# A change to a kernel

A Trainium2 kernel in raw Bass. Each change is traced through the code before it is run; then its result is given, and at the end why.

## The inputs

From the reference program:

~~~python
kernel_name = 'mk_gnn_resnorm_d2_gnn_r32_7e04f8'
~~~

The reference program's inputs, by name, type and shape:

~~~text
x: float32 [3125, 128]
src: int32 [53125]
dst: int32 [53125]
edge_attr_64: float32 [53125, 64]
L0_gnn_Wq: float32 [128, 128]
L0_gnn_bq: float32 [128]
L0_gnn_Wk: float32 [128, 128]
L0_gnn_bk: float32 [128]
L0_gnn_Wv: float32 [128, 128]
L0_gnn_bv: float32 [128]
L0_gnn_Wo: float32 [128, 128]
L0_gnn_bo: float32 [128]
L0_gnn_g1: float32 [128]
L0_gnn_b1: float32 [128]
L0_gnn_g2: float32 [128]
L0_gnn_b2: float32 [128]
L0_gnn_W1: float32 [128, 512]
L0_gnn_bf1: float32 [512]
L0_gnn_W2: float32 [512, 128]
L0_gnn_bf2: float32 [128]
L1_gnn_Wq: float32 [128, 128]
L1_gnn_bq: float32 [128]
L1_gnn_Wk: float32 [128, 128]
L1_gnn_bk: float32 [128]
L1_gnn_Wv: float32 [128, 128]
L1_gnn_bv: float32 [128]
L1_gnn_We: float32 [64, 128]
L1_gnn_Wskip: float32 [128, 128]
L1_gnn_bskip: float32 [128]
L1_gnn_g1: float32 [128]
L1_gnn_b1: float32 [128]
L1_gnn_g2: float32 [128]
L1_gnn_b2: float32 [128]
L1_gnn_Wf1: float32 [128, 512]
L1_gnn_bf1: float32 [512]
L1_gnn_Wf2: float32 [512, 128]
L1_gnn_bf2: float32 [128]
~~~

## The kernel

This version passes the check below. Parts that the changes do not touch are left out, as marked.

~~~python
from contextlib import ExitStack
import concourse.bass as bass
from concourse import mybir
F32 = mybir.dt.float32
BF16 = mybir.dt.bfloat16
I32 = mybir.dt.int32
U32 = mybir.dt.uint32
U8 = mybir.dt.uint8
ACT = mybir.ActivationFunctionType
ALU = mybir.AluOpType
AX = mybir.AxisListType
ENG = mybir.EngineType
ds = bass.ds
P = 128
N = 3125
E = 53125
D = 128
H = 8
C = D // H
FF = 512
ED = 64
NB = 26
NP = NB * P
J = 16
G = 26
T = J * G
EP = T * P
CH = G * P
TK = 4
TP = T // TK
BW = 10 * D
BIG = 3e38
START = 32
EPS = 1e-5
SLOTS = 3
ROW = 2 * (J + 1)
def build(nc, a, out):
    kv_table = nc.dram_tensor("kv_table", (NP, 2 * D), F32, kind="Internal").ap()
    rel_dram = nc.dram_tensor("rel_dram", (G, J * P), BF16, kind="Internal").ap()
    block_dram = nc.dram_tensor("block_dram", (G, J), I32, kind="Internal").ap()
    gate_dram = nc.dram_tensor("gate_dram", (G, ROW), F32, kind="Internal").ap()
    edge_gates = nc.dram_tensor("edge_gates", (J, 4, CH), U8, kind="Internal").ap()
    with ExitStack() as ctx:
        def sb(name, shape, dt=F32):
            return ctx.enter_context(nc.sbuf_tensor(name, shape, dt))
        def sem(name):
            return ctx.enter_context(nc.semaphore(name))
        X = sb("X", [P, NP])
        Y = sb("Y", [P, NP])
        QT = sb("QT", [P, NP + P])
        AGG = sb("AGG", [P, NP + P])
        KV = sb("KV", [P, SLOTS, J, 2 * D])
        OHT = sb("OHT", [P, 2, 2, 8 * P])
        OH = sb("OH", [P, J * P])
        REL = sb("REL", [P, J * P], BF16)
        PR = sb("PR", [P, 2, 512])
        EA = sb("EA", [2 * ED, J // 2 * P])
        GATES = sb("GATES", [P, 4 * CH + 4], U8)
        FIRST, SAMER, LOOP1 = [GATES[:, n * CH:(n + 1) * CH] for n in range(3)]
        SAME = GATES[:, 3 * CH:4 * CH + 4]
        GA = sb("GA", [P, SLOTS, P + 1], BF16)
        GF = sb("GF", [P, SLOTS, P], BF16)
# ... lines 63 to 67 left out
        iota_row = sb("iota_row", [P, P])
# ... lines 69 to 77 left out
        BIAS = sb("BIAS", [3, BW], BF16)
# ... lines 79 to 87 left out
        GB = sb("GB", [P, 4, D])
        MEAN = sb("MEAN", [P, NB])
        RS = sb("RS", [P, NB])
        SD = sb("SD", [P, NB])
        BN = sb("BN", [P, NB, 6])
        TMP = sb("TMP", [P, 768])
        Ls = sb("Ls", [P, P])
        FW = sb("FW", [P, P])
        MX = sb("MX", [P, P])
        DS = sb("DS", [P, P + 1])
        PT = sb("PT", [P, P + 1])
        PM = sb("PM", [P, P])
        SUG = sb("SUG", [P, P + 32])
        SU, gain = SUG[:, 0:P], SUG[:, P + 31:P + 32]
        ZB = sb("ZB", [P, P])
        AL = sb("AL", [P, P])
# ... lines 104 to 111 left out
        RCD = sb("RCD", [P, J])
        RCS = sb("RCS", [P, SLOTS, J])
        PC = sb("PC", [P, 4])
        PS = [ctx.enter_context(nc.psum_tensor(f"PS{b}", [P, 512], F32)) for b in range(8)]
# ... lines 116 to 125 left out
        bias_lo = Y[0:3, 512:960].bitcast(BF16)
        bias_rest = Y[0:3, 960:960 + 896]
        dst_edge = OHT[:, 1, 1, 0:T].bitcast(I32)
        prep = kv_flat[:, 2 * J * 2 * D:3 * J * 2 * D]
        dst_first = prep[:, 0:T].bitcast(I32)
        dstC = prep[0:TP, 512:1026].bitcast(I32)
        srcC = prep[0:TP, 1026:1538].bitcast(I32)
        relC = prep[0:TP, 1538:1794].bitcast(BF16)
        blkC = prep[0:TP, 1794:1798].bitcast(I32)
        firstC, samerC, loopC, sameC = [prep[0:TP, 1798 + n * P:1798 + (n + 1) * P].bitcast(U8) for n in range(4)]
        countC = prep[0:TP, 2310:2822]
        passC = prep[0:TP, 2822:2826]
        seen_rows, pass_rows, own_seen = [prep[0:TP, 2832 + n * 420:2832 + n * 420 + T + 1] for n in range(3)]
        seenC = prep[0:TP, 4092:4096]
        own_tiles = Y[0:TP, 0:T]
        count_rows, same_rows = PS[4][0:TP, 0:T], PS[5][0:TP, 0:T]
        last_dst = Y[0:G, 1900:1916].bitcast(I32)
        prev_dst = Y[0:G, 1916:1932].bitcast(I32)
        same_tile = Y[0:G, 1932:1948]
        gate_rows = Y[0:G, 1948:1948 + ROW]
        tiles = lambda x: x.rearrange("p (k e) -> p k e", k=TK)
        slots = lambda x: x.rearrange("p (h j) -> p h j", j=J + 1)
        max_col, sum_col = max_before[:, 31:32], sum_before[:, 31:32]
        gain_at_d = PS[6][:, P:P + J]
        logits_t, alpha_t = PS[6][:, 0:P], PS[7][:, 0:P]
        S = {n: sem(n) for n in """x_loaded x2_loaded dst_loaded dste_loaded gates_in first_weights weights_loaded
            rel_stored block_loaded gate_stored edges_stored edges_loaded
            rel_loaded gate_loaded out_stored""".split()}
        counts = """we_zeroed consts_made rel_made gate_made prep_step kv_copied kv_free gates_made loops_step seen_step
            pool_go sp_go stat_step moment_step var_ready sd_ready rs_ready
            xn_ready tp_ready ht_ready proj_ready q_made x_kept
            ln_affine ln_last att_ready res_ready hidden_ready gelu_ready ffn_ready ffn_added
            shift_made out_made out2_made bias_made bias_step warmed x_summed x_shifted x_out batch_step
            oht_ready oht2_step oht2_ready qe_ready prod_done e_ready e_used l_ready lt_ready
            fwd_done bwd_done max_turned carry_row max_kept max_back shift_done d_ready exp_ready
            gain_done weight_done sum_done total_done sums_turned zrow_done sums_kept sums_back zin_done z_done inv_done
            alpha_done rc_done rcd_done at_ready rce_ready rcs_ready oh_ready pv_ready agg_ready
            pc_ready act_col count_turned ga_ready
            """.split()
        S.update((n, sem(n)) for n in counts)
        def values(row, at, n, engine, most):
            return nc.values_load_multi_w_load_instructions(row[0:1, ds(at, n)], engines=(engine,), min_val=0, max_val=most,
                                                               skip_runtime_bounds_check_because="they come from dst, which holds indices of nodes")[1]
        def pipelined(eng, *stages, slots=2, unroll=4):
            top = max(ahead for f, ahead in stages)
            def step(n, first, k):
                for f, ahead in stages:
                    if first is None or 0 <= first + ahead < NB:
                        f(n + ahead, (k + ahead) % slots)
            for n in range(-top, 0):
                step(n, n, n)
            trips = (NB - top) // unroll
            with eng.Fori(0, trips) as i:
# ... lines 179 to 182 left out
        def blocks(eng, f, first=0, end=NB, unroll=4):
            trips = (end - first) // unroll
            with eng.Fori(0, trips) as i:
                for k in range(unroll):
                    f(i * unroll + (first + k), (first + k) % 2)
            for n in range(first + unroll * trips, end):
                f(n, n % 2)
        def done(name, n):
            return S[name], n + START
        def rounds(f, eng):
            f(0, 0, soft=False, sums=False)
            f(1, 1, sums=False)
            with eng.Fori(0, 7) as i:
                for k in range(3):
                    f(i * 3 + (2 + k), 2 + k, i)
            f(23, 23)
            f(24, 24)
            f(25, 25, more=False)
            f(26, 26, logits=False, more=False)
            f(27, 27, logits=False, soft=False, more=False)
# ... lines 203 to 209 left out
            def __init__(self, eng, name):
                self.eng, self.s, self.n = eng, S[name], 0
            def run(self, ins):
                ins.then_inc(self.s, 1)
                self.n += 1
                self.eng.wait_ge(self.s, self.n + START)
        block = ctx.enter_context(nc.Block())
        @block.sync
        def _(sp):
# ... lines 219 to 226 left out
            sp.dma_start(dst_edge, a["dst_edge"]).then_inc(S["dste_loaded"], 16)
            sp.dma_start(dst_first, row(a["dst_first"]).broadcast_to([P, T])).then_inc(S["dste_loaded"], 16)
            sp.dma_start(prev_dst, a["dst_ends"][0]).then_inc(S["gates_in"], 16)
            sp.dma_start(last_dst, a["dst_ends"][1]).then_inc(S["gates_in"], 16)
            sp.dma_start(first_row[:, :], row(a["dst_first"])).then_inc(S["block_loaded"], 16)
            sp.wait_ge(*done("rel_made", 2))
            sp.dma_start(flat(rel_dram).rearrange("(p n) -> p n", p=TP), relC).then_inc(S["rel_stored"], 16)
            sp.dma_start(flat(block_dram).rearrange("(p n) -> p n", p=TP), blkC).then_inc(S["rel_stored"], 16)
            sp.wait_ge(*done("gate_made", 3))
            sp.dma_start(gate_dram, gate_rows).then_inc(S["gate_stored"], 16)
            sp.wait_ge(*done("loops_step", 13))
            for n, gate in enumerate((firstC, samerC, loopC, sameC)):
                sp.dma_start(bass.AP(edge_gates.tensor, n * CH, [[P, G], [TK * 4 * CH, J // TK], [4 * CH, TK], [1, P]]),
# ... lines 240 to 246 left out
            for l in range(2):
                def store(n, k):
                    sp.wait_ge(*done("kv_copied", n + (l * NB + 1)))
                    sp.sem_inc(S["sp_go"], 1)
                    sp.dma_start(kv_table[ds(n * P, P), :], kv_out[k]).then_inc(kv_stored[k], 16)
                def stored(n, k):
                    sp.wait_ge(kv_stored[k], n * 4 + (16 - 4 * k + 16 * kv_uses[k] * l))
                    sp.sem_inc(S["kv_free"], 1)
                def indices(n, c, i=0):
                    s, u = c % SLOTS, i + (c // SLOTS + uses[c % SLOTS] * l)
                    if l or c >= SLOTS:
                        sp.wait_ge(gathered[s][1], u * 128)
                    sp.sem_inc(S["sp_go"], 1)
                    sp.dma_start(idx[:, s, :], a["src_batch"][ds(n, 1), :, :].rearrange("a p j -> (a p) j")).then_inc(idx_loaded[s], 16)
                def places(n):
                    sp.wait_ge(*done("oht_ready", n * 2 + 2 * G * l))
                    sp.wait_ge(*done("oht2_ready", n * 2 + 2 * G * l))
                    sp.sem_inc(S["sp_go"], 1)
                    sp.dma_start(REL[:, :], rel_dram[ds(n, 1), :].broadcast_to([P, J * P])).then_inc(S["rel_loaded"], 16)
                def row_gates(n):
                    sp.wait_ge(*done("carry_row", n + G * l))
                    sp.sem_inc(S["sp_go"], 1)
                    sp.dma_start(gates[:, :], gate_dram[ds(n, 1), :].broadcast_to([P, ROW])).then_inc(S["gate_loaded"], 16)
                def features(n, hh):
                    sp.wait_ge(*done("e_ready", n * 4 + (2 * hh - 2)))
                    sp.sem_inc(S["sp_go"], 1)
                    sp.dma_start(EA[:, hh * 4 * P:(hh + 1) * 4 * P], a["edge_batch"][ds(n, 1), :, hh * 4 * P:(hh + 1) * 4 * P]
                                 .rearrange("a p j -> (a p) j")).then_inc(ea_loaded[hh], 16)
# ... lines 275 to 283 left out
                def round(n, c, i=0):
                    if c + 3 < G:
                        indices(n + 3, c + 3, i)
                    if l and c + 1 < G:
                        features(n + 1, 0)
                    if c:
                        row_gates(n)
                    if l and c + 1 < G:
                        features(n + 1, 1)
                    if c + 2 < G:
                        places(n + 2)
# ... lines 295 to 301 left out
            for b0, b1 in ((0, DVE_OUT // 2), (DVE_OUT, (DVE_OUT + full) // 2), (DVE_OUT // 2, DVE_OUT), ((DVE_OUT + full) // 2, full)):
                if b1 <= DVE_OUT:
                    sp.wait_ge(*done("out_made", b1))
                else:
                    sp.wait_ge(*done("out2_made", (NB if b1 == full else b1) - DVE_OUT))
                sp.dma_start(out[b0 * P:b1 * P, :].rearrange("(b p) d -> p b d", p=P),
                             Y[:, b0 * P:b1 * P].rearrange("p (b d) -> p b d", b=b1 - b0)).then_inc(S["out_stored"], 16)
# ... lines 309 to 311 left out
        def _(pool):
            g = nc.gpsimd
            g.memset(We[:, :], 0.0).then_inc(S["we_zeroed"], 1)
            g.memset(ones[:, :], 1.0).then_inc(S["consts_made"], 1)
            g.memset(ones3[:, :], 1.0).then_inc(S["consts_made"], 1)
            g.memset(one_col[:, :], 1.0).then_inc(S["consts_made"], 1)
            g.memset(ident[:, :], 0.0).then_inc(S["consts_made"], 1)
            g.memset(hsel[:, :], 1.0).then_inc(S["consts_made"], 1)
            g.memset(max_row[:, :], 0.0).then_inc(S["consts_made"], 1)
            g.memset(sum_rows[:, :], 0.0).then_inc(S["consts_made"], 1)
            g.memset(SUG[:, :], 0.0).then_inc(S["consts_made"], 1)
            g.memset(QT[:, NP:NP + P], 0.0).then_inc(S["consts_made"], 1)
            g.memset(minus_big[:, :], -BIG).then_inc(S["consts_made"], 1)
            pool.wait_ge(*done("consts_made", 10))
            g.affine_select(out=ident[:, :], in_=ident[:, :], compare_op=ALU.not_equal, fill=1.0,
                            base=0, pattern=[[-1, P]], channel_multiplier=1).then_inc(S["consts_made"], 1)
            by_head = hsel[:, :].rearrange("p (h c) -> p h c", h=H)
            g.affine_select(out=by_head, in_=by_head, compare_op=ALU.is_ge, fill=0.0,
                            base=0, pattern=[[-C, H], [0, C]], channel_multiplier=1).then_inc(S["consts_made"], 1)
            g.iota(iota_row[:, :], pattern=[[1, P]], base=0, channel_multiplier=0,
                   allow_small_or_imprecise_dtypes=True).then_inc(S["consts_made"], 1)
            g.iota(minus_part[:, :], pattern=[[-P, 2]], base=0, channel_multiplier=-1,
                   allow_small_or_imprecise_dtypes=True).then_inc(S["consts_made"], 1)
            g.iota(iota_part[:, :], pattern=[[P, 2]], base=0, channel_multiplier=1,
                   allow_small_or_imprecise_dtypes=True).then_inc(S["consts_made"], 1)
            pool.wait_ge(*done("consts_made", 12))
            g.affine_select(out=by_head, in_=by_head, compare_op=ALU.is_ge, fill=0.0,
                            base=C - 1, pattern=[[C, H], [0, C]], channel_multiplier=-1).then_inc(S["consts_made"], 1)
            g.memset(own_tiles, 1.0).then_inc(S["gates_made"], 1)
            g.memset(SAME[:, CH:CH + 4], 0).then_inc(S["gates_made"], 1)
            by_tile = own_tiles.rearrange("p (q k) -> p q k", k=TK)
            pool.wait_ge(*done("gates_made", 1))
            g.affine_select(out=by_tile, in_=by_tile, compare_op=ALU.is_equal, fill=0.0,
                            base=0, pattern=[[-1, TP], [0, TK]], channel_multiplier=1).then_inc(S["gates_made"], 1)
            g.memset(AGG[:, :], 0.0).then_inc(S["gates_made"], 1)
            pool.wait_ge(S["weights_loaded"], 16 * WEIGHTS)
            for l in range(2):
                if l:
                    def keep(n, k):
                        pool.wait_ge(*done("xn_ready", n + (2 * NB + 1)))
                        pool.sem_inc(S["pool_go"], 1)
                        g.tensor_copy(X[:, ds(n * P, P)], xn[k]).then_inc(S["x_kept"], 1)
# ... lines 354 to 356 left out
                def gather(n, c, i=0):
                    s, u = c % SLOTS, i + (c // SLOTS + 1 + uses[c % SLOTS] * l)
                    pool.wait_ge(idx_loaded[s], u * 16)
                    for hh in range(2):
                        pool.wait_ge(*done("agg_ready", n * 4 + (4 * G * l + 2 * hh + 2 - 4 * SLOTS)))
                        pool.sem_inc(S["pool_go"], 1)
                        for j in range(hh * 8, hh * 8 + 8):
                            g.indirect_dma_start(KV[:, s, j, :], None, kv_table,
                                                 bass.IndirectOffsetOnAxis(ap=idx[:, s, j:j + 1], axis=0)).then_inc(gathered[s][hh], 16)
# ... lines 366 to 370 left out
                if l:
                    x3 = X[:, :].rearrange("p (n d) -> p n d", n=NB)
                    g.tensor_tensor(x3, x3, GB[:, 3, :].unsqueeze(1).broadcast_to([P, NB, D]), ALU.add).then_inc(S["x_shifted"], 1)
                if l == 0:
                    def sum_residuals(n, k):
                        pool.wait_ge(*done("res_ready", n + 1))
                        at = ds(n * P, P)
                        pool.sem_inc(S["pool_go"], 1)
                        g.tensor_tensor(X[:, at], X[:, at], Y[:, at], ALU.add).then_inc(S["x_summed"], 1)
                    blocks(pool, sum_residuals)
                else:
                    def affine(n, k):
                        at = ds(n * P, P)
                        pool.wait_ge(*done("xn_ready", n + (3 * NB + 1)))
                        pool.sem_inc(S["pool_go"], 1)
                        g.tensor_tensor(Y[:, at], Y[:, at], GB[:, 0, :], ALU.mult).then_inc(S["ln_affine"], 1)
                        pool.wait_ge(*done("ln_affine", n * 3 + 1))
                        pool.wait_ge(*done("tp_ready", n + (3 * NB - 1)))
                        pool.sem_inc(S["pool_go"], 1)
                        g.tensor_tensor(hN[k], Y[:, at], GB[:, 1, :], ALU.add).then_inc(S["ln_affine"], 1)
                        pool.wait_ge(*done("ln_affine", n * 3 + 2))
                        pool.sem_inc(S["pool_go"], 1)
                        g.tensor_tensor(Y[:, at], Y[:, at], GB[:, 1, :], ALU.add).then_inc(S["ln_affine"], 1)
                    blocks(pool, affine)
                    def scale_last(n, k):
                        pool.wait_ge(*done("xn_ready", n + (4 * NB + 1)))
                        pool.wait_ge(*done("x_out", n - 1))
                        g.tensor_tensor(hN[k], xn[k], GB[:, 2, :], ALU.mult).then_inc(S["ln_last"], 1)
                    blocks(pool, scale_last)
        @block.scalar
        def _(act):
            sc = nc.scalar
            warmed = Steps(act, "warmed")
            def warm(function):
                warmed.run(sc.activation(cols[0:1, 7:8], ones[0:1, 0:1], function))
            def roots(n):
                warm(ACT.Sqrt)
                act.wait_ge(*done("var_ready", n))
                sc.activation(SD[:, :], RS[:, :], ACT.Sqrt).then_inc(S["sd_ready"], 1)
            def w(dst, src, name="weights_loaded"):
                act.dma_start(dst, src).then_inc(S[name], 16)
# ... lines 412 to 416 left out
            w(Wo[:, :], a["L0_gnn_Wo"])
            act.wait_ge(*done("we_zeroed", 1))
            for b in range(2):
                w(We[b * ED:(b + 1) * ED, b * D:(b + 1) * D], a["L1_gnn_We"])
# ... lines 421 to 424 left out
            w(GB[:, :, :].rearrange("p a d -> p (a d)"), row(a["L1_affine"]).broadcast_to([P, 4 * D]))
            act.wait_ge(*done("consts_made", 16))
            act.wait_ge(S["first_weights"], 16 * FIRST_WEIGHTS)
            for l in range(2):
                if l == 0:
                    roots(1)
                def turned(n, k):
                    act.wait_ge(*done("tp_ready", n + (2 * NB * l + 1)))
                    act.wait_ge(*done("proj_ready", n + (NB * l - 1)))
                    if l == 0:
                        sc.activation(hT[k % 2], PS[k % 2][:, 0:P], ACT.Identity, bias=gb[:, 1:2], scale=gb[:, 0:1]).then_inc(S["ht_ready"], 1)
                    else:
                        sc.activation(hT[k % 2], PS[k % 2][:, 0:P], ACT.Copy).then_inc(S["ht_ready"], 1)
                def keys_values(n, k):
                    act.wait_ge(*done("q_made", n + (NB * l + 1)))
                    act.wait_ge(*done("kv_free", n + (NB * l - 3)))
                    sc.activation(kv_out[k], PS[2 + k % 2][:, D:3 * D], ACT.Copy).then_inc(S["kv_copied"], 1)
                pipelined(act, (turned, 2), (keys_values, 0), slots=4)
                def one_hots(n):
                    act.wait_ge(S["rel_loaded"], n * 16 + (16 * G * l + 16))
                    act.wait_ge(*done("qe_ready", n * 4 + 4 * G * l))
                    for nf in range(2):
                        sc.activation(OHT[:, 1, nf, :], REL[:, 8 * P:16 * P], ACT.Abs, bias=minus_part[:, nf:nf + 1]).then_inc(S["oht2_step"], 1)
                    for nf in range(2):
                        act.wait_ge(*done("oht2_step", n * 2 + (2 * G * l + nf + 1)))
                        sc.activation(OHT[:, 1, nf, :], OHT[:, 1, nf, :], ACT.Relu, bias=one_col[:, 0:1], scale=-1.0).then_inc(S["oht2_ready"], 1)
# ... lines 451 to 469 left out
                def scale_at_d(n, c):
                    act.wait_ge(*done("rce_ready", n + (G * l + 1)))
                    act.wait_ge(*done("act_col", n * (2 * J) + (2 * T * l - 2 * J)))
                    sc.activation(RCS[:, c % SLOTS, :], gain_at_d, ACT.Copy).then_inc(S["rcs_ready"], 1)
                def exponentials(n):
                    act.wait_ge(*done("d_ready", n * 2 + (2 * G * l + 2)))
                    sc.activation(PT[:, :], DS[:, :], ACT.Exp).then_inc(S["exp_ready"], 1)
                def gates_of(n, c):
                    if l == 0 and c == 0:
                        act.wait_ge(S["edges_loaded"], 16 * H)
                    sc.activation(GA[:, c % SLOTS, :], SAME[:, ds(n * P, P + 1)], ACT.Identity, bias=minus_big[:, 0:1], scale=BIG)                        .then_inc(S["ga_ready"], 1)
                    sc.activation(GF[:, c % SLOTS, :], FIRST[:, ds(n * P, P)], ACT.Identity, bias=minus_big[:, 0:1], scale=BIG)                        .then_inc(S["ga_ready"], 1)
# ... lines 482 to 496 left out
                act.wait_ge(S["rel_stored"], 32)
                act.wait_ge(*done("rel_made", 3))
                act.wait_ge(S["block_loaded"], 32)
                warm(ACT.Exp)
                one_hots(0)
                act.wait_ge(*done("gates_made", 4))
                rounds(round, act)
                roots(2 if l == 0 else 4)
                def gelus(n, k):
                    act.wait_ge(*done("hidden_ready", n + (NB * l + 1)))
                    act.wait_ge(*done("ffn_ready", n + (NB * l - 1)))
                    for c in range(4):
                        sc.activation(gT[k][:, c, :], PS[2 + k][:, c * P:(c + 1) * P], ACT.Gelu,
                                      bias=bf1[l][:, c:c + 1]).then_inc(S["gelu_ready"], 1)
# ... lines 511 to 519 left out
            def normalise_last(n, k):
                at, one = ds(n * P, P), ds(n, 1)
                sc.activation(Y[:, at], X[:, at], ACT.Identity, bias=SD[:, one], scale=RS[:, one]).then_inc(S["out2_made"], 1)
            blocks(act, normalise_last, first=DVE_OUT)
        @block.tensor
        def _(pe):
            te = nc.tensor
            for n in counts:
                pe.sem_inc(S[n], START)
            pe.wait_ge(*done("consts_made", 16))
            pe.wait_ge(*done("loops_step", 7))
            ends = tiles(countC)[:, :, P - 1]
            for k in range(TK):
# ... lines 533 to 538 left out
            for l in range(2):
                Wd = (3 + l) * D
                def turn(n, k):
                    pe.wait_ge(*done("xn_ready", n + (2 * NB * l + 1)))
                    pe.wait_ge(*done("ht_ready", n + (2 * NB * l - 1)))
                    te.transpose(PS[k][:, 0:P], xn[k], ident[:, :]).then_inc(S["tp_ready"], 1)
                def project(n, k):
                    pe.wait_ge(*done("ht_ready", n + (2 * NB * l + 1)))
                    pe.wait_ge(*done("kv_copied", n + (NB * l - 1)))
                    te.matmul(PS[2 + k][:, 0:Wd], ones3[:, :], Bp[l], start=True, stop=False)
                    te.matmul(PS[2 + k][:, 0:Wd], hT[k], Wp[l][:, :], start=False, stop=True).then_inc(S["proj_ready"], 1)
                pipelined(pe, (turn, 2), (project, 0))
                pe.wait_ge(S["block_loaded"], 32)
                pe.wait_ge(*done("q_made", NB * (l + 1)))
                pe.wait_ge(*done("kv_copied", NB * (l + 1)))
                pe.wait_ge(S["weights_loaded"], 16 * WEIGHTS)
                blks = [None] * 8
                def queries_of(n, q):
                    if q % 2 == 0:
                        blks[:] = values(block_row, n * J + 4 * q, 8, ENG.PE, NP - P)
                        pe.wait_ge(*done("oht2_ready" if q // 2 else "oht_ready", n * 2 + (2 * G * l + 2)))
                    pe.wait_ge(*done("prod_done", n * 4 + (4 * G * l + q - 1)))
                    for m in range(4):
                        blk = blks[q % 2 * 4 + m]
                        o = PS[q % 2][:, m * P:(m + 1) * P]
                        e0 = ((4 * q + m) % 8) * P
                        te.matmul(o, OHT[:, q // 2, 0, e0:e0 + P], QT[:, ds(blk, P)], start=True, stop=False)
                        last = te.matmul(o, OHT[:, q // 2, 1, e0:e0 + P], QT[:, ds(blk + P, P)], start=False, stop=True)
                    last.then_inc(S["qe_ready"], 1)
                def edge_part(n, q):
                    if q % 2 == 0:
                        pe.wait_ge(ea_loaded[q // 2], n * 16 + 16)
                    pe.wait_ge(*done("e_used", n * 4 + (q - 1)))
                    for m in range(2):
                        e0 = (2 * q + m) * P
                        last = te.matmul(PS[2 + q % 2][:, 2 * m * D:2 * (m + 1) * D], EA[:, e0:e0 + P], We[:, :], start=True, stop=True)
                    last.then_inc(S["e_ready"], 1)
                def turn_logits(n):
                    pe.wait_ge(*done("l_ready", n * 4 + (4 * G * l + 4)))
                    pe.wait_ge(*done("rcs_ready", n + G * l))
                    te.transpose(logits_t, Ls[:, :], ident[:, :]).then_inc(S["lt_ready"], 1)
                def turn_alpha(n):
                    pe.wait_ge(*done("alpha_done", n + (G * l + 1)))
                    te.transpose(alpha_t, AL[:, :], ident[:, :]).then_inc(S["at_ready"], 1)
                def spread_gains(n):
                    pe.wait_ge(*done("rcd_done", n + (G * l + 1)))
                    te.matmul(gain_at_d, hsel[:, :], RCD[:, :], start=True, stop=True).then_inc(S["rce_ready"], 1)
                def add_up(n, c, q):
                    if q == 0:
                        pe.wait_ge(*done("oh_ready", n * 2 + (2 * G * l + 2)))
                    pe.wait_ge(*done("pv_ready", n * 4 + (4 * G * l + q + 1)))
                    pe.wait_ge(*done("act_col", n * (2 * J) + (2 * T * l + 8 * (q - 1))))
                    for m in range(4):
                        j = 4 * q + m
                        last = te.matmul(PS[4 + q % 2][:, m * P:(m + 1) * P], KV[:, c % SLOTS, j, D:2 * D],
                                         OH[:, j * P:(j + 1) * P], start=True, stop=True)
                    last.then_inc(S["agg_ready"], 1)
# ... lines 596 to 632 left out
                for n in range(NB):
                    k = n % 2
                    pe.wait_ge(*done("res_ready", n + (NB * l - 1)))
                    if l == 0:
                        te.matmul(PS[k][:, 0:P], ones3[:, :], bo, start=True, stop=False)
                        te.matmul(PS[k][:, 0:P], AGG[:, n * P:(n + 1) * P], Wo[:, :], start=False, stop=True).then_inc(S["att_ready"], 1)
                    else:
                        te.transpose(PS[k][:, 0:P], AGG[:, n * P:(n + 1) * P], ident[:, :]).then_inc(S["att_ready"], 1)
                pe.wait_ge(*done("res_ready", NB * (l + 1)))
                def turn2(n, k):
                    if l == 0:
                        pe.wait_ge(*done("xn_ready", n + (NB + 1)))
                    else:
                        pe.wait_ge(*done("ln_affine", n * 3 + 2))
                    pe.wait_ge(*done("ht_ready", n + ((2 * l + 1) * NB - 1)))
                    te.transpose(PS[k][:, 0:P], (hN if l else xn)[k], ident[:, :]).then_inc(S["tp_ready"], 1)
                def widen(n, k):
                    pe.wait_ge(*done("ht_ready", n + ((2 * l + 1) * NB + 1)))
                    pe.wait_ge(*done("gelu_ready", n * 4 + (4 * NB * l - 4)))
                    for c in range(4):
                        last = te.matmul(PS[2 + k][:, c * P:(c + 1) * P], W1[l][:, c * P:(c + 1) * P], hT[k], start=True, stop=True)
                    last.then_inc(S["hidden_ready"], 1)
                def narrow(n, k):
                    pe.wait_ge(*done("gelu_ready", n * 4 + (4 * NB * l + 4)))
                    pe.wait_ge(*done("ffn_added", n + (NB * l - 1)))
                    o = PS[4 + k][:, 0:P]
                    te.matmul(o, ones3[:, :], bf2[l], start=True, stop=False)
                    for c in range(4):
                        last = te.matmul(o, gT[k][:, c, :], W2[l][:, c, :], start=False, stop=(c == 3))
                    last.then_inc(S["ffn_ready"], 1)
# ... lines 663 to 665 left out
        def _(dve):
            v = nc.vector
            def scan(o, gate, data, init, op0, op1):
                return v.tensor_tensor_scan(o, gate, data, init, op0, op1)
            def block_stats(src, n):
                v.bn_stats(BN[:, ds(n, 1), :].rearrange("p a c -> p (a c)"), src[:, ds(n * P, P)]).then_inc(S["stat_step"], 1)
# ... lines 672 to 688 left out
            def normalise(o, src, n):
                return v.tensor_scalar(o, src[:, ds(n * P, P)], MEAN[:, ds(n, 1)], RS[:, ds(n, 1)], ALU.subtract, ALU.mult)
            dve.wait_ge(S["dst_loaded"], 32)
            before_edge, edge_dst, after_edge = [tiles(dstC[:, n:n + TK * P]) for n in range(3)]
            v.tensor_scalar(blkC, edge_dst[:, :, 0], 7, 7, ALU.logical_shift_right, ALU.logical_shift_left).then_inc(S["rel_made"], 1)
            v.tensor_tensor(tiles(sameC), edge_dst, before_edge, ALU.is_equal).then_inc(S["loops_step"], 1)
            v.tensor_tensor(tiles(loopC), edge_dst, tiles(srcC), ALU.is_equal).then_inc(S["loops_step"], 1)
            v.tensor_tensor(tiles(firstC), edge_dst, before_edge[:, :, 0:1].broadcast_to([TP, TK, P]), ALU.is_equal).then_inc(S["loops_step"], 1)
            v.tensor_tensor(passC, edge_dst[:, :, P - 1], before_edge[:, :, 0], ALU.is_equal).then_inc(S["loops_step"], 1)
            dve.wait_ge(*done("rel_made", 1))
            v.tensor_tensor(tiles(relC), edge_dst, blkC.unsqueeze(2).broadcast_to([TP, TK, P]), ALU.subtract).then_inc(S["rel_made"], 1)
            dve.wait_ge(*done("loops_step", 4))
            v.memset(tiles(sameC)[:, :, 0:1], 0).then_inc(S["loops_step"], 1)
            v.memset(tiles(samerC)[:, :, 0:1], 0).then_inc(S["loops_step"], 1)
            dve.wait_ge(*done("loops_step", 5))
            scan(countC, sameC, loopC, 0.0, ALU.mult, ALU.add).then_inc(S["loops_step"], 1)
            v.tensor_copy(tiles(samerC)[:, :, 1:P], tiles(sameC)[:, :, 1:P][:, :, ::-1]).then_inc(S["loops_step"], 1)
            dve.wait_ge(S["dste_loaded"], 32)
            v.tensor_tensor(rel_edge[:, :], dst_edge, dst_first[:, :], ALU.subtract).then_inc(S["rel_made"], 1)
            dve.wait_ge(S["gates_in"], 32)
            v.memset(gate_rows, -BIG).then_inc(S["gate_made"], 1)
            v.tensor_tensor(same_tile, last_dst, prev_dst, ALU.is_equal).then_inc(S["gate_made"], 1)
            dve.wait_ge(*done("gate_made", 2))
            v.tensor_scalar(slots(gate_rows)[:, :, 1:J + 1], same_tile.unsqueeze(1).broadcast_to([G, 2, J]), 1.0, BIG,
                            ALU.subtract, ALU.mult).then_inc(S["gate_made"], 1)
            bias = Steps(dve, "bias_step")
            def split_biases(first, end):
                c, w = slice(first * D, end * D), (end - first) * D
                raw, parts = bias_raw[:, c], BIAS[:, c]
                hi, mid, lo, rest = bias_hi[:, 0:w], bias_mid[:, 0:w], bias_lo[:, 0:w], bias_rest[:, 0:w]
                bias.run(v.tensor_copy(hi, raw))
                bias.run(v.tensor_tensor(rest, raw, hi, ALU.subtract))
                bias.run(v.tensor_copy(mid, rest))
                bias.run(v.tensor_tensor(lo, rest, mid, ALU.subtract))
                bias.run(v.tensor_scalar(parts, hi, ident[0:3, 0:1], None, ALU.mult))
                bias.run(v.scalar_tensor_tensor(parts, mid, ident[0:3, 1:2], parts, ALU.mult, ALU.add))
                bias.run(v.scalar_tensor_tensor(parts, lo, ident[0:3, 2:3], parts, ALU.mult, ALU.add))
                dve.sem_inc(S["bias_made"], 1)
            dve.wait_ge(S["first_weights"], 16 * FIRST_WEIGHTS)
            dve.wait_ge(*done("consts_made", 16))
            v.tensor_reduce(dsel[:, :], ident[:, :].rearrange("p (h j) -> p j h", h=H), AX.X, ALU.add).then_inc(S["prep_step"], 1)
            split_biases(0, 3)
            dve.wait_ge(*done("count_turned", 1))
            dve.wait_ge(*done("gates_made", 3))
            v.memset(seen_rows[:, 0:1], 0.0).then_inc(S["loops_step"], 1)
            v.tensor_copy(pass_rows[:, 0:T], same_rows).then_inc(S["loops_step"], 1)
            dve.wait_ge(*done("loops_step", 10))
            scan(seen_rows[:, 1:T + 1], pass_rows[:, 0:T], count_rows, 0.0, ALU.mult, ALU.add).then_inc(S["loops_step"], 1)
            dve.wait_ge(*done("loops_step", 11))
            v.tensor_tensor(own_seen[:, 0:T], seen_rows[:, 0:T], own_tiles, ALU.mult).then_inc(S["seen_step"], 1)
            dve.wait_ge(*done("seen_step", 1))
            v.tensor_reduce(seenC, own_seen[:, 0:T].rearrange("p (q k) -> p k q", k=TK), AX.X, ALU.add).then_inc(S["seen_step"], 1)
            v.scalar_tensor_tensor(loopC, countC, 1.0, loopC, ALU.is_equal, ALU.mult).then_inc(S["loops_step"], 1)
            dve.wait_ge(*done("loops_step", 12))
            dve.wait_ge(*done("seen_step", 2))
            v.tensor_tensor(tiles(countC), tiles(firstC), seenC.unsqueeze(2).broadcast_to([TP, TK, P]), ALU.mult).then_inc(S["seen_step"], 1)
            dve.wait_ge(*done("seen_step", 3))
            v.tensor_tensor(loopC, loopC, countC, ALU.is_gt).then_inc(S["loops_step"], 1)
            dve.wait_ge(S["x_loaded"], 16)
            blocks(dve, lambda n, k: block_stats(X, n), end=NB // 2, unroll=6)
            dve.wait_ge(S["x2_loaded"], 16)
            blocks(dve, lambda n, k: block_stats(X, n), first=NB // 2, unroll=6)
            inv_std(1)
            for l in range(2):
                def normal(n, k):
                    dve.wait_ge(*done("tp_ready", n + (2 * NB * l - 1)))
                    if l:
                        dve.wait_ge(*done("x_kept", n - 1))
                    normalise(xn[k], X, n).then_inc(S["xn_ready"], 1)
                def queries(n, k):
                    at = ds(n * P, P)
                    dve.wait_ge(*done("proj_ready", n + (NB * l + 1)))
                    if l:
                        dve.wait_ge(*done("x_kept", n + 1))
                        v.tensor_tensor(Y[:, at], PS[2 + k][:, 3 * D:4 * D], X[:, at], ALU.add).then_inc(S["batch_step"], 1)
                    v.tensor_scalar(QT[:, at], PS[2 + k][:, 0:D], 0.25, None, ALU.mult).then_inc(S["q_made"], 1)
                def one_hots1(n):
                    dve.wait_ge(S["rel_loaded"], n * 16 + (16 * G * l + 16))
                    dve.wait_ge(*done("qe_ready", n * 4 + (4 * G * l - 2)))
                    for nf in range(2):
                        yield v.tensor_scalar(OHT[:, 0, nf, :], REL[:, 0:8 * P], iota_part[:, nf:nf + 1], None,
                                              ALU.is_equal).then_inc(S["oht_ready"], 1)
                def add_edges(n, c, i, q):
                    s, u = c % SLOTS, i + (c // SLOTS + 1 + uses[c % SLOTS] * l)
                    if q % 2 == 0:
                        dve.wait_ge(gathered[s][q // 2], u * 128)
                    if l:
                        dve.wait_ge(*done("e_ready", n * 4 + (q + 1)))
                        kv = KV[:, s, 4 * q:4 * q + 4, :].rearrange("p j (t d) -> p j t d", t=2)
                        ep = PS[2 + q % 2][:, :].rearrange("p (j d) -> p j d", j=4).unsqueeze(2).broadcast_to([P, 4, 2, D])
                        v.tensor_tensor(kv, kv, ep, ALU.add).then_inc(S["e_used"], 1)
                def products(n, c, q):
                    if l:
                        dve.wait_ge(*done("e_used", n * 4 + (q + 1)))
                    dve.wait_ge(*done("qe_ready", n * 4 + (4 * G * l + q + 1)))
                    dve.wait_ge(*done("l_ready", n * 4 + (4 * G * l + q - 1)))
                    v.tensor_tensor(PR[:, q % 2, :].rearrange("p (j d) -> p j d", j=4), KV[:, c % SLOTS, 4 * q:4 * q + 4, 0:D],
                                    PS[q % 2][:, :].rearrange("p (j d) -> p j d", j=4), ALU.mult).then_inc(S["prod_done"], 1)
                def add_products(n, q):
                    dve.wait_ge(*done("prod_done", n * 4 + (4 * G * l + q + 1)))
                    if q == 0:
                        dve.wait_ge(*done("lt_ready", n + G * l))
                    v.tensor_reduce(Ls[:, :].rearrange("p (h j) -> p j h", h=H)[:, 4 * q:4 * q + 4, :],
                                    PR[:, q % 2, :].rearrange("p (j h c) -> p j h c", j=4, h=H), AX.X, ALU.add).then_inc(S["l_ready"], 1)
                of = lambda x, n: x[:, ds(n * P, P)]
                def forward_max(n, c):
                    dve.wait_ge(*done("lt_ready", n + (G * l + 1)))
                    dve.wait_ge(*done("ga_ready", n * 2 + (2 * G * l + 2)))
                    scan(FW[:, :], GA[:, c % SLOTS, 0:P], logits_t, -BIG, ALU.add, ALU.max).then_inc(S["fwd_done"], 1)
                def backward_max(n, c):
                    dve.wait_ge(*done("fwd_done", n + (G * l + 1)))
                    scan(MX[:, ::-1], GA[:, c % SLOTS, 1:P + 1][:, ::-1], FW[:, ::-1], -BIG, ALU.add, ALU.max).then_inc(S["bwd_done"], 1)
                by_slot = lambda x: slots(x)[:, :, 1:J + 1]
                earlier = lambda x: slots(x)[:, :, 0:J]
                def turn_max(n):
                    dve.wait_ge(*done("fwd_done", n + (G * l + 1)))
                    dve.wait_ge(*done("max_kept", n + G * l))
                    v.transpose(by_slot(max_row[:, :]), FW[:, P - 32:P]).then_inc(S["max_turned"], 1)
                def carry_max(n):
                    dve.wait_ge(S["gate_loaded"], n * 16 + (16 * G * l + 16))
                    dve.wait_ge(*done("max_turned", n + (G * l + 1)))
                    scan(mrow[:, :], gates[:, :], max_row[:, :], 0.0, ALU.add, ALU.max).then_inc(S["carry_row"], 1)
                def max_back(n):
                    dve.wait_ge(*done("carry_row", n + (G * l + 1)))
                    v.transpose(max_before[:, :], earlier(mrow[:, :])).then_inc(S["max_back"], 1)
                    v.tensor_copy(slots(max_row[:, :])[:, :, 0], slots(mrow[:, :])[:, :, J]).then_inc(S["max_kept"], 1)
                def shifts(n, c):
                    dve.wait_ge(*done("max_back", n + (G * l + 1)))
                    dve.wait_ge(*done("bwd_done", n + (G * l + 1)))
                    v.scalar_tensor_tensor(MX[:, :], GF[:, c % SLOTS, :], max_col, MX[:, :], ALU.add, ALU.max).then_inc(S["shift_done"], 1)
                    dve.wait_ge(*done("shift_done", n + (G * l + 1)))
                    v.tensor_tensor(DS[:, 0:P], logits_t, MX[:, :], ALU.subtract).then_inc(S["d_ready"], 1)
                    v.tensor_scalar(DS[:, P:P + 1], max_col, MX[:, 0:1], 0.0, ALU.subtract, ALU.min).then_inc(S["d_ready"], 1)
                p_of = PT if l else PM
                def segment_sums(n):
                    dve.wait_ge(*done("exp_ready", n + (G * l + 1)))
                    if l == 0:
                        v.scalar_tensor_tensor(PM[:, :], of(LOOP1, n), 1.0, PT[:, 0:P], ALU.add, ALU.mult).then_inc(S["weight_done"], 1)
                    v.tensor_tensor(gain, PT[:, P:P + 1], FIRST[:, ds(n * P + (P - 1), 1)], ALU.mult).then_inc(S["gain_done"], 1)
                    if l == 0:
                        dve.wait_ge(*done("weight_done", n + 1))
                    scan(SU, of(SAME, n), p_of[:, 0:P], 0.0, ALU.mult, ALU.add).then_inc(S["sum_done"], 1)
                def totals(n):
                    dve.wait_ge(*done("sum_done", n + (G * l + 1)))
                    scan(ZB[:, ::-1], of(SAMER, n), SUG[:, P - 1::-1], 0.0, ALU.mult, ALU.max).then_inc(S["total_done"], 1)
                def turn_sums(n):
                    dve.wait_ge(*done("sum_done", n + (G * l + 1)))
                    dve.wait_ge(*done("gain_done", n + (G * l + 1)))
                    dve.wait_ge(*done("sums_kept", n + G * l))
                    v.transpose(by_slot(sum_rows[:, :]), SUG[:, P - 32:P + 32]).then_inc(S["sums_turned"], 1)
                def carry_sum(n):
                    dve.wait_ge(*done("sums_turned", n + (G * l + 1)))
                    scan(zrow[:, :], sum_rows[:, ROW:2 * ROW], sum_rows[:, 0:ROW], 0.0, ALU.mult, ALU.add).then_inc(S["zrow_done"], 1)
                def sums_back(n):
                    dve.wait_ge(*done("zrow_done", n + (G * l + 1)))
                    v.transpose(sum_before[:, :], earlier(zrow[:, :])).then_inc(S["sums_back"], 1)
                    v.tensor_copy(slots(sum_rows[:, 0:ROW])[:, :, 0], slots(zrow[:, :])[:, :, J]).then_inc(S["sums_kept"], 1)
                def alphas(n):
                    dve.wait_ge(*done("sums_back", n + (G * l + 1)))
                    v.tensor_tensor(cols[:, 2:3], sum_col, PT[:, P:P + 1], ALU.mult).then_inc(S["zin_done"], 1)
                    dve.wait_ge(*done("zin_done", n + (G * l + 1)))
                    dve.wait_ge(*done("total_done", n + (G * l + 1)))
                    v.scalar_tensor_tensor(ZB[:, :], of(FIRST, n), cols[:, 2:3], ZB[:, :], ALU.mult, ALU.add).then_inc(S["z_done"], 1)
                    dve.wait_ge(*done("z_done", n + (G * l + 1)))
                    v.reciprocal(ZB[:, :], ZB[:, :]).then_inc(S["inv_done"], 1)
                    dve.wait_ge(*done("inv_done", n + (G * l + 1)))
                    v.tensor_tensor(AL[:, :], p_of[:, 0:P], ZB[:, :], ALU.mult).then_inc(S["alpha_done"], 1)
                    v.scalar_tensor_tensor(cols[:, 3:4], FIRST[:, ds(n * P, 1)], cols[:, 2:3], ZB[:, 0:1], ALU.mult, ALU.mult).then_inc(S["rc_done"], 1)
                def gains(n):
                    dve.wait_ge(*done("rc_done", n + (G * l + 1)))
                    dve.wait_ge(*done("rce_ready", n + G * l))
                    v.tensor_scalar(RCD[:, :], dsel[:, :], cols[:, 3:4], None, ALU.mult).then_inc(S["rcd_done"], 1)
                def windows(n, hh):
                    if hh == 0:
                        dve.wait_ge(*done("agg_ready", n * 4 + 4 * G * l))
                    v.tensor_tensor(OH[:, hh * 8 * P:(hh + 1) * 8 * P].rearrange("p (m n) -> p m n", m=8),
                                    iota_row[:, :].unsqueeze(1).broadcast_to([P, 8, P]),
                                    rel_edge[:, ds(n * J + 8 * hh, 8)].unsqueeze(2).broadcast_to([P, 8, P]),
                                    ALU.is_equal).then_inc(S["oh_ready"], 1)
                def weigh(n, c, q):
                    if q == 0:
                        dve.wait_ge(*done("at_ready", n + (G * l + 1)))
                    v4 = KV[:, c % SLOTS, 4 * q:4 * q + 4, D:2 * D].rearrange("p m (h c) -> p m h c", h=H)
                    at = alpha_t.rearrange("p (h j) -> p j h", h=H)[:, 4 * q:4 * q + 4, :].unsqueeze(3).broadcast_to([P, 4, H, C])
                    v.tensor_tensor(v4, v4, at, ALU.mult).then_inc(S["pv_ready"], 1)
                def round(n, c, i=0, logits=True, soft=True, sums=True, more=True):
                    if logits:
                        add_edges(n, c, i, 0)
                    if soft:
                        forward_max(n - 1, c - 1)
                    if logits:
                        products(n, c, 0)
                    if soft:
                        turn_max(n - 1)
                        backward_max(n - 1, c - 1)
                        carry_max(n - 1)
                    if logits:
                        add_edges(n, c, i, 1)
                        add_products(n, 0)
                    if soft:
                        max_back(n - 1)
# ... lines 890 to 906 left out
                    if logits:
                        add_products(n, 2)
                    if soft:
                        carry_sum(n - 1)
                    if logits:
                        add_edges(n, c, i, 3)
                        products(n, c, 3)
                    if soft:
                        sums_back(n - 1)
                        windows(n - 1, 0)
                        alphas(n - 1)
                        gains(n - 1)
                        windows(n - 1, 1)
                    if logits:
                        add_products(n, 3)
                    if soft:
                        for q in range(4):
                            weigh(n - 1, c - 1, q)
                pipelined(dve, (normal, 3), (queries, 0))
                if l:
                    dve.wait_ge(*done("batch_step", NB))
                    dve.wait_ge(*done("x_kept", NB))
                if l == 0:
                    split_biases(3, 10)
                dve.wait_ge(S["rel_stored"], 32)
                for ins in one_hots1(0):
                    pass
                rounds(round, dve)
                def residual(n, k):
                    at = ds(n * P, P)
                    dve.wait_ge(*done("att_ready", n + (NB * l + 1)))
                    v.tensor_tensor(Y[:, at], PS[k][:, 0:P], (Y if l else X)[:, at], ALU.add).then_inc(S["res_ready"], 1)
                def residual_stats(n, k):
                    dve.wait_ge(*done("res_ready", n + (NB * l + 1)))
                    block_stats(Y, n)
                pipelined(dve, (residual, 1), (residual_stats, 0))
                inv_std(2 if l == 0 else 4)
                def normal2(n, k):
                    if l == 0:
                        dve.wait_ge(*done("tp_ready", n + (NB - 1)))
                        normalise(xn[k], Y, n).then_inc(S["xn_ready"], 1)
                    else:
                        normalise(Y[:, ds(n * P, P)], Y, n).then_inc(S["xn_ready"], 1)
                def turned2(n, k):
                    dve.wait_ge(*done("tp_ready", n + ((2 * l + 1) * NB + 1)))
                    dve.wait_ge(*done("hidden_ready", n + (NB * l - 1)))
                    if l == 0:
                        v.tensor_scalar(hT[k], PS[k][:, 0:P], gb[:, 2:3], gb[:, 3:4], ALU.mult, ALU.add).then_inc(S["ht_ready"], 1)
                    else:
                        v.tensor_copy(hT[k], PS[k][:, 0:P]).then_inc(S["ht_ready"], 1)
                def add_ffn(n, k):
                    at = ds(n * P, P)
                    dve.wait_ge(*done("ffn_ready", n + (NB * l + 1)))
                    if l == 0:
                        dve.wait_ge(*done("x_summed", n + 1))
                        v.tensor_tensor(X[:, at], PS[4 + k][:, 0:P], X[:, at], ALU.add).then_inc(S["ffn_added"], 1)
                    else:
                        dve.wait_ge(*done("ln_affine", n * 3 + 3))
                        v.tensor_tensor(Y[:, at], PS[4 + k][:, 0:P], Y[:, at], ALU.add).then_inc(S["ffn_added"], 1)
                def ffn_stats(n, k):
                    dve.wait_ge(*done("ffn_added", n + (NB * l + 1)))
                    block_stats(Y if l else X, n)
# ... lines 969 to 971 left out
            def normal3(n, k):
                dve.wait_ge(*done("ln_last", n - 1))
                normalise(xn[k], Y, n).then_inc(S["xn_ready"], 1)
            def add_input(n, k):
                at = ds(n * P, P)
                dve.wait_ge(*done("ln_last", n + 1))
                v.tensor_tensor(X[:, at], X[:, at], hN[k], ALU.add).then_inc(S["x_out"], 1)
            def out_stats(n, k):
                dve.wait_ge(*done("x_out", n + 1))
                block_stats(X, n)
# ... lines 982 to 985 left out
DVE_OUT = 14
FIRST_WEIGHTS = 3
WEIGHTS = 11
_SHAPED = ["L0_gnn_Wo", "L0_gnn_W1", "L0_gnn_W2", "L1_gnn_We", "L1_gnn_Wf1", "L1_gnn_Wf2"]
_BIASES = ["L0_gnn_bq", "L0_gnn_bk", "L0_gnn_bv", "L1_gnn_bq", "L1_gnn_bk", "L1_gnn_bv", "L1_gnn_bskip", "L0_gnn_bo",
           "L0_gnn_bf2", "L1_gnn_bf2"]
_AFFINE = ("g1", "b1", "g2", "b2")
def kernel(**inputs):
# ... lines 994 to 1027 left out
    for name, v in arrays.items():
        dt = U32 if name == "src_batch" else mybir.dt.from_np(v.dtype)
        a[name] = nc.dram_tensor(f"in_{name}", v.shape, dt, kind="ExternalInput").ap()
    out = nc.dram_tensor("out_0", (N, D), F32, kind="ExternalOutput").ap()
# ... lines 1032 to 1035 left out
~~~

## The check

Each version is built for the chip and then run in the instruction-level simulator with its race detector on. The run must end, and the outputs must be finite and agree with the reference within bounds. A version can fail by a data race, a semaphore race, a deadlock, NaN or inf, wrong values, a read of memory that it has not written, or a refusal by the build. The simulator fills memory that was never written with NaN and refuses most reads of bytes that still belong to an earlier tile.

## Change 1, to the kernel above

~~~diff
--- before.py
+++ after.py
@@ -147,11 +147,12 @@
         slots = lambda x: x.rearrange("p (h j) -> p h j", j=J + 1)
         max_col, sum_col = max_before[:, 31:32], sum_before[:, 31:32]
         gain_at_d = PS[6][:, P:P + J]
+        iota_psum = PS[2][:, 0:P]
         logits_t, alpha_t = PS[6][:, 0:P], PS[7][:, 0:P]
         S = {n: sem(n) for n in """x_loaded x2_loaded dst_loaded dste_loaded gates_in first_weights weights_loaded
             rel_stored block_loaded gate_stored edges_stored edges_loaded
             rel_loaded gate_loaded out_stored""".split()}
-        counts = """we_zeroed consts_made rel_made gate_made prep_step kv_copied kv_free gates_made loops_step seen_step
+        counts = """we_zeroed consts_made rel_made gate_made prep_step kv_copied kv_free gates_made loops_step seen_step iota_kept
             pool_go sp_go stat_step moment_step var_ready sd_ready rs_ready
             xn_ready tp_ready ht_ready proj_ready q_made x_kept
             ln_affine ln_last att_ready res_ready hidden_ready gelu_ready ffn_ready ffn_added
@@ -862,7 +863,7 @@
                     if hh == 0:
                         dve.wait_ge(*done("agg_ready", n * 4 + 4 * G * l))
                     v.tensor_tensor(OH[:, hh * 8 * P:(hh + 1) * 8 * P].rearrange("p (m n) -> p m n", m=8),
-                                    iota_row[:, :].unsqueeze(1).broadcast_to([P, 8, P]),
+                                    (iota_row if l else iota_psum)[:, :].unsqueeze(1).broadcast_to([P, 8, P]),
                                     rel_edge[:, ds(n * J + 8 * hh, 8)].unsqueeze(2).broadcast_to([P, 8, P]),
                                     ALU.is_equal).then_inc(S["oh_ready"], 1)
                 def weigh(n, c, q):
@@ -928,6 +929,9 @@
                     dve.wait_ge(*done("x_kept", NB))
                 if l == 0:
                     split_biases(3, 10)
+                    dve.wait_ge(*done("kv_copied", NB))
+                    v.tensor_copy(iota_psum, iota_row[:, :]).then_inc(S["iota_kept"], 1)
+                    dve.wait_ge(*done("iota_kept", 1))
                 dve.wait_ge(S["rel_stored"], 32)
                 for ins in one_hots1(0):
                     pass
~~~

### Trace

1. The hunks in order.
   - Hunk 1 adds the view `iota_psum = PS[2][:, 0:P]` (bank 2, 512 bytes per partition) and the semaphore `iota_kept` in `counts`.
   - Hunk 2 makes in0 of `windows` `iota_psum` in layer 0 and `iota_row` in layer 1.
   - Hunk 3, layer 0 only, after `split_biases(3, 10)`: a wait on `kv_copied`, a `tensor_copy` from `iota_row` into bank 2, and a wait on `iota_kept`.

2. The view and the semaphore. `PS[2]` is [128, 512] F32, so columns 0..127 lie within one bank. The names in `S` come to about a hundred, plus a few per-slot ones; against the 256 on the core, of which some are reserved, one more fits. PE raises every name in `counts` by 32, and `done("iota_kept", 1)` waits for 33. Could the copy's increment precede that raise? The copy waits for `kv_copied` = 26 + 32. That value depends on `proj_ready`, which PE signals after its raising loop. Only one copy increments the name, so the wait has a single meaning.

3. Legality. The copy is VectorE, F32 SBUF to F32 PSUM, a 4-byte write. `windows` then takes in0 from PSUM, in1 `rel_edge` from SBUF, and writes `OH` in SBUF. The skill's PSUM page allows a Vector instruction one tensor input from PSUM, and this has exactly one. The shape stays [128, 8, 128] with a zero step over the 8. `iota_psum` is an access pattern already, and `[:, :]` followed by `unsqueeze` works on such views, as on the pattern `alpha_t` derives from.

4. Is bank 2 free when the copy writes? Before it, `project` wrote `PS[2 + k][:, 0:Wd]`; the last even trip is n=24, and n=25 uses bank 3. Layer 0 has Wd=384, so columns 0..127 hold queries, read by `queries` on VectorE, and columns 128..383 are read by ScalarE in `keys_values`. ScalarE for n=25 waits for `q_made` 26 before the copy that brings `kv_copied` to 26. The wait therefore orders all three users before the write: the PE projections through `proj_ready`, the query reads through `q_made`, and the ScalarE reads directly. Without it, VectorE and ScalarE could meet in bank 2; with it, they cannot.

5. Does that wait deadlock? `kv_copied` 26 needs `kv_free` 22 from the sync queue, PE projections and VectorE queries. VectorE issued all queries inside `pipelined(dve, (normal, 3), (queries, 0))`, before the wait. ScalarE runs `keys_values` before `one_hots`. The order of the sync queue's stores against `places(0)` and `places(1)` is in omitted lines. `places(1)` would need `one_hots1(0)`, which now comes later; only if it stood ahead of the stores would a cycle form, and no printed line shows that. PE already waits for `kv_copied` 26 before `queries_of`, on which `products(0, ...)` depends.

6. Is the source valid? `iota_row` is made by the first iota, and VectorE waited for `consts_made` 16 (10 memsets, 2 selects, 3 iotas, 1 select). The skill says VectorE's pipeline drain does not protect a same-engine read after write; `dve.wait_ge(*done("iota_kept", 1))` stands between the copy and the first `windows`.

7. Does anything overwrite bank 2 during layer 0's rounds? `queries_of` writes banks 0 and 1, `add_up` banks 4 and 5, gains and logits bank 6, alpha bank 7. `edge_part` writes `PS[2 + q % 2]`, but its waits `ea_loaded[...] n * 16 + 16` and `e_used n * 4 + (q - 1)` carry no layer offset, and VectorE increments `e_used` only under `if l:`. It belongs to layer 1 alone. PE's `round` is partly left out, so its call is not seen. Trips n=0, a middle n=12 and n=25 all read the same unchanged 0..127 row.

8. Who writes bank 2 next? `widen` for n=0, after `ht_ready` 27, incremented by VectorE's `turned2`, which follows every layer-0 `windows`. Moreover, PE's `add_up` waits for `oh_ready` n * 2 + 2, so by n=25 all 52 window reads have completed. That closes the write-after-read. In layer 1, `edge_part` writes bank 2 too, but `l` selects `iota_row` there. `start=True` in `widen` also removes any dependence on the copied data.

9. Values: the F32 integers 0..127 are copied exactly, so the equality comparison gives the same `OH`. The riskiest access is the copy into bank 2 beside ScalarE's key and value reads, closed by `dve.wait_ge(*done("kv_copied", NB))`. The unseen order of the sync queue leaves a small doubt. The forecast is a pass.

Verdict before the run: it passes the check (chance of passing: 90 in 100).

### Result

The version passed the check. It also gave the right result on a Trainium2 chip.

## Why change 1 passed

A near version failed with a data race:

~~~text
PsumBankConflict: PSUM bank conflict (core 0): DVE READ(PS7) and the earlier PE WRITE(PS7) both use PSUM bank 7, partitions 0-31, and nothing orders them: the earlier instruction is PE instruction #160 and engine DVE is only synchronized with PE instructions through #151.
Prior Instruction I-8115 :  PE Matmult wait:S[alpha_done]>=33 out=[dt.float32@PS7_set:[[512, 128], [1, 128]]] in=[dt.float32@ident_set:[[128, 128], [1, 128]], dt.float32@AL_set:[[128, 128], [1, 128]]] start_tensor_calc=True stop_tensor_calc=True is_transpose=True tile_size=(128, 128) tile_position=(0, 0)  update:S[at_ready]++1
[cut]
~~~

From that version to this one:

~~~diff
--- before.py
+++ after.py
@@ -148,5 +148,5 @@
         max_col, sum_col = max_before[:, 31:32], sum_before[:, 31:32]
         gain_at_d = PS[6][:, P:P + J]
-        iota_psum = PS[7][:, P:2 * P]
+        iota_psum = PS[2][:, 0:P]
         logits_t, alpha_t = PS[6][:, 0:P], PS[7][:, 0:P]
         S = {n: sem(n) for n in """x_loaded x2_loaded dst_loaded dste_loaded gates_in first_weights weights_loaded
@@ -728,5 +728,4 @@
             dve.wait_ge(S["first_weights"], 16 * FIRST_WEIGHTS)
             dve.wait_ge(*done("consts_made", 16))
-            v.tensor_copy(iota_psum, iota_row[:, :]).then_inc(S["iota_kept"], 1)
             v.tensor_reduce(dsel[:, :], ident[:, :].rearrange("p (h j) -> p j h", h=H), AX.X, ALU.add).then_inc(S["prep_step"], 1)
             split_biases(0, 3)
@@ -863,8 +862,7 @@
                 def windows(n, hh):
                     if hh == 0:
-                        dve.wait_ge(*done("iota_kept", 1))
                         dve.wait_ge(*done("agg_ready", n * 4 + 4 * G * l))
                     v.tensor_tensor(OH[:, hh * 8 * P:(hh + 1) * 8 * P].rearrange("p (m n) -> p m n", m=8),
-                                    iota_psum.unsqueeze(1).broadcast_to([P, 8, P]),
+                                    (iota_row if l else iota_psum)[:, :].unsqueeze(1).broadcast_to([P, 8, P]),
                                     rel_edge[:, ds(n * J + 8 * hh, 8)].unsqueeze(2).broadcast_to([P, 8, P]),
                                     ALU.is_equal).then_inc(S["oh_ready"], 1)
@@ -932,4 +930,7 @@
                 if l == 0:
                     split_biases(3, 10)
+                    dve.wait_ge(*done("kv_copied", NB))
+                    v.tensor_copy(iota_psum, iota_row[:, :]).then_inc(S["iota_kept"], 1)
+                    dve.wait_ge(*done("iota_kept", 1))
                 dve.wait_ge(S["rel_stored"], 32)
                 for ins in one_hots1(0):
~~~

The risk is a PSUM bank shared by two engines. The PSUM page of the Trainium skill says that two engines must not touch one bank and quadrant at once, whatever the columns, and asks for ordering by bank.

The near version kept the row in `PS[7][:, P:2 * P]`, in the bank of `alpha_t`. Its message names a DVE read of PS7 against PE's transpose into PS7, which waits on `alpha_done` at 33 and updates `at_ready`. The reader is likely the second `windows` call: `windows(n - 1, 1)` comes after `alphas(n - 1)`, which raises `alpha_done`, and before `weigh`, which first waits for `at_ready`. Disjoint columns did not help.

Here the row lies in bank 2. In layer 0's rounds the printed PE lines write banks 0, 1, 4, 5, 6 and 7; `edge_part`, which uses bank 2, counts on `e_used`, raised only under `if l:`. Before the copy, `dve.wait_ge(*done("kv_copied", NB))` orders PE's projections and ScalarE's last reads of bank 2. Afterwards, `widen` waits for `ht_ready`, which VectorE's `turned2` raises after all layer-0 windows. Layer 1 reads `iota_row`, so `edge_part` may overwrite the bank.

The trace in hindsight. The forecast was right. Steps 4, 7 and 8 decided it: the users of bank 2 before, during and after the row's life. Step 3's count of one PSUM input also holds.



Steps 5 and 7 rested partly on left-out lines, the sync queue's order and PE's `round`. The run settles both doubts for this version: no deadlock, and no conflict found in bank 2. The chip result was right as well. Step 9 named the copy as the riskiest access; the near version's message points rather to the window reads during the rounds, which step 7 covers.

To carry over. When a constant moves into PSUM and is read over a long phase, list every other engine's access to that whole bank before, during and after the phase; disjoint columns in the bank give no protection.
